# A change to a kernel

A Trainium2 kernel in raw Bass. Each change is traced through the code before it is run; then its result is given, and at the end why.

## The inputs

From the reference program:

~~~python
kernel_name = 'mk_conv_seq_d1_conv_nchw512_aa349c'
_drawn_inputs = setup_inputs
def setup_inputs(seed: int = 0):
    np.random.seed(seed)
    _w = jnp.asarray
    def _rec_inputs():
        import jax
        import jax.numpy as jnp
        _gk = jax.random.key(seed)
        x = -0.000125 + 0.9999 * jax.random.normal(jax.random.fold_in(_gk, 1), (4, 512, 128, 128), jnp.float32)
        return x
    x = _rec_inputs()
    def _L0_conv_setup():
        import jax, jax.numpy as jnp
        import numpy as np
        DIM = 512
        NB = 8
        BS = DIM // NB
        MODES = (64, 33)
        LAM = 0.01
        B, H, W = (4, 128, 128)
        def _complex_linear(zr, zi, wr, wi, br, bi):
            yr = jnp.einsum('bhwni,nij->bhwnj', zr, wr) - jnp.einsum('bhwni,nij->bhwnj', zi, wi) + br
            yi = jnp.einsum('bhwni,nij->bhwnj', zr, wi) + jnp.einsum('bhwni,nij->bhwnj', zi, wr) + bi
            return (yr, yi)
        def _softshrink(y, lam):
            return jnp.sign(y) * jnp.maximum(jnp.abs(y) - lam, 0.0)
        key = jax.random.key(seed)
        ks = jax.random.split(key, 10)
        f32 = jnp.float32
        return {'x': jax.random.normal(ks[0], (B, DIM, H, W), dtype=f32), 'w1_real': jax.random.normal(ks[1], (NB, BS, BS), dtype=f32) * 0.02, 'w1_imag': jax.random.normal(ks[2], (NB, BS, BS), dtype=f32) * 0.02, 'b1_real': jax.random.normal(ks[3], (NB, BS), dtype=f32) * 0.02, 'b1_imag': jax.random.normal(ks[4], (NB, BS), dtype=f32) * 0.02, 'w2_real': jax.random.normal(ks[5], (NB, BS, BS), dtype=f32) * 0.02, 'w2_imag': jax.random.normal(ks[6], (NB, BS, BS), dtype=f32) * 0.02, 'b2_real': jax.random.normal(ks[7], (NB, BS), dtype=f32) * 0.02, 'b2_imag': jax.random.normal(ks[8], (NB, BS), dtype=f32) * 0.02, 'fuse_w': jax.random.normal(ks[9], (DIM, DIM), dtype=f32) * 0.02}
    _L0_conv_all = _L0_conv_setup()
    _L0_conv_in = {k: v for k, v in _L0_conv_all.items() if k in ('w1_real', 'w1_imag', 'b1_real', 'b1_imag', 'w2_real', 'w2_imag', 'b2_real', 'b2_imag', 'fuse_w', )}
    del _L0_conv_all
    return {
        "x": x,
        "L0_conv_w1_real": _L0_conv_in["w1_real"],
        "L0_conv_w1_imag": _L0_conv_in["w1_imag"],
        "L0_conv_b1_real": _L0_conv_in["b1_real"],
        "L0_conv_b1_imag": _L0_conv_in["b1_imag"],
        "L0_conv_w2_real": _L0_conv_in["w2_real"],
        "L0_conv_w2_imag": _L0_conv_in["w2_imag"],
        "L0_conv_b2_real": _L0_conv_in["b2_real"],
        "L0_conv_b2_imag": _L0_conv_in["b2_imag"],
        "L0_conv_fuse_w": _L0_conv_in["fuse_w"],
    }
def setup_inputs(seed=0):
    import zlib
    import numpy as np
    out = dict(_drawn_inputs(seed))
    spreads = {}
    factors = {'L0_conv_w1_real': 8.0,
     'L0_conv_w1_imag': 8.0,
     'L0_conv_b1_real': 8.0,
     'L0_conv_b1_imag': 8.0,
     'L0_conv_w2_real': 8.0,
     'L0_conv_w2_imag': 8.0,
     'L0_conv_b2_real': 8.0,
     'L0_conv_b2_imag': 8.0}
    for name, (base, spread) in spreads.items():
        noise = np.random.default_rng([zlib.crc32(name.encode()), seed]).standard_normal(out[name].shape)
        drawn = base * np.exp(spread * noise) if base else spread * noise
        out[name] = jnp.asarray(drawn.astype(out[name].dtype))
    for name, factor in factors.items():
        out[name] = (out[name] * factor).astype(out[name].dtype)
    return out
~~~

## The kernel

This version passes the check below.

~~~python
import concourse.bass as bass
from concourse import mybir
from contextlib import ExitStack
B, C, H, W = 4, 512, 128, 128
NB, BS = 8, 64
KH, KW = 64, 33
LAM = 0.01
P = 128
CB = C // P
R2 = 2 * KW
SN = 96
NCONST = R2 + 6 * P
XB = 4
XH = 8
XE = 8
X_JOBS = H // XH
S1_JOBS = P // 8
S2_JOBS = (KW + 7) // 8
LN = 352
L_JOBS = KH * KW // LN
T_JOBS = 5
I1_KW = 3
I1_JOBS = KW // I1_KW
EG = [(0, 4), (4, 8), (8, 10), (10, 11)]
TH = 4
TP = TH * W
TILES = H // TH
UN = 4
X_LIST = [("x", j) for j in range(X_JOBS)]
def forward_list(with_next_x):
    xs = iter(X_LIST)
    def some_x(n):
        return [next(xs) for _ in range(n)] if with_next_x else []
    jobs = [("s1", j) for j in range(S1_JOBS)]
    jobs += some_x(1)
    for j in range(S2_JOBS):
        jobs += [("s2", j)] + some_x(1 if j == 0 else 2 if j < 4 else 0)
    layers = [("l1", 0)]
    for j in range(1, L_JOBS):
        layers += [("l1", j), ("l2", j - 1)]
    layers.append(("l2", L_JOBS - 1))
    for n, job in enumerate(layers):
        jobs += [job] + some_x(1 if n % 3 == 1 else 0)
        if job == ("l1", L_JOBS - 1):
            jobs += [("t", 0), ("t", 1)]
    jobs += [("i1", 0), ("i1", 1), ("i1", 2), ("t", 2), ("t", 3), ("i1", 3), ("i1", 4), ("t", 4)]
    for j in range(5, I1_JOBS):
        jobs += some_x(1 if j < 9 else 0) + [("i1", j)]
    return jobs + [("none", 0)] * (-len(jobs) % 4)
MIDDLE, LAST = forward_list(True), forward_list(False)
BEFORE = [[job for job in MIDDLE[n::4] if job[0] != "none"][-1] for n in range(4)]
assert all(stage in ("i1", "x") for stage, _ in BEFORE)
N_MIDDLE = sum(stage != "none" for stage, _ in MIDDLE)
N_IMAGE = X_JOBS + (CB - 1) * N_MIDDLE + sum(stage != "none" for stage, _ in LAST)
assert sum(job[0] == "x" for job in MIDDLE) == X_JOBS and N_IMAGE == CB * N_MIDDLE
def spectral_mix(nc, x, mlp, bias, fuse_t, const, out, spill):
    fp32 = mybir.dt.float32
    fp32r = mybir.dt.float32r
    ALU = mybir.AluOpType
    ACT = mybir.ActivationFunctionType
    x_rows = x.rearrange("b (k c) h w -> (b k) c h w", c=P)
    x_pix = x.rearrange("b (k c) h w -> b c k (h w)", c=P)
    out_pix = out.rearrange("b (k c) h w -> b c k (h w)", c=P)
    spill_r = spill.rearrange("b h m c -> b m h c")
    with ExitStack() as ctx:
        def sb(name, shape, dt=fp32):
            return ctx.enter_context(nc.sbuf_tensor(name, shape, dt))
        def sem(name):
            return ctx.enter_context(nc.semaphore(name))
        cst = sb("cst", [P, NCONST])
        f_w = cst[:, 0:SN]
        f_hr, f_hi, g_hr, g_hi, g_w, ident = [cst[:, R2 + P * n:R2 + P * (n + 1)] for n in range(6)]
        g_w = g_w[0:R2, :]
        fuse_hi = sb("fuse_hi", [P, CB, C], fp32r)
        fuse_lo = sb("fuse_lo", [P, CB, C], fp32r)
        mlp_w = sb("mlp_w", [P, 4, P])
        mlp_b = sb("mlp_b", [P, 4])
        zero = sb("zero", [P, 4, BS])
        xin = sb("xin", [P, XB, XH, W])
        big = sb("big", [P, P * P])
        xT = big[:, :].rearrange("p (h c) -> p h c", c=P)
        xt = big[:, 0:4 * CB * TP].rearrange("p (n k q) -> p n k q", n=4, k=CB)
        et = big[0:R2, 4 * CB * TP:6 * CB * TP].rearrange("p (n h c) -> p n h c", n=2, h=TH)
        ot = big[:, 6 * CB * TP:8 * CB * TP].rearrange("p (n k q) -> p n k q", n=2, k=CB)
        fuse_raw = big[:, 0:CB * C].rearrange("p (k o) -> p k o", k=CB)
        modes = sb("modes", [P, 2, KW * KH])
        modes_k = modes[:, :, :].rearrange("p g (m k) -> p g m k", k=KH)
        u = modes[:, :, :].rearrange("p g n -> p (g n)")[:, 0:2 * CB * TP].rearrange("p (n q) -> p n q", q=TP)
        hid = sb("hid", [P, 2, 2, LN])
        yt = sb("yt", [P, 2, 2, LN])
        clip = sb("clip", [P, 2, LN])
        ymz = sb("ymz", [P, 2, 2, LN])
        with nc.sbuf_tensor("fwd", [P, P * R2], fp32) as fwd:
            Bw = fwd[:, :].rearrange("p (c m) -> p c m", m=R2)
            V = fwd[:, 0:KW * P].rearrange("p (m c) -> p m c", c=P)
        u_hi = sb("u_hi", [P, 2, CB, TP], fp32r)
        u_lo = sb("u_lo", [P, 2, CB, TP], fp32r)
        sb("fwd_rest", [P, P * R2 - 4 * CB * TP])
        E = sb("E", [P, 2, KW, P])
        xearly = E[:, :, :, :].rearrange("p r m c -> p (r m c)")[:, 0:XE * XH * W].rearrange("p (n h w) -> p n h w", n=XE, h=XH)
        ps = ctx.enter_context(nc.psum_tensor("ps", [P, 8, 512], fp32))
        def bank(k, half):
            return ps[:, 2 * (k % 4) + half, :]
        def s1_out(k, half):
            return bank(k, half)[:, 0:4 * SN].rearrange("p (c m) -> p c m", m=SN)[:, :, 0:R2]
        def slot(k, p0):
            return ps[p0:p0 + 64, 2 * (k % 4):2 * (k % 4) + 2, :].rearrange("p a n -> p (a n)")
        fuse_in = sem("fuse_in")
        fuse_hi_ready, fuse_lo_ready = sem("fuse_hi_ready"), sem("fuse_lo_ready")
        zeroed = sem("zeroed")
        w_in, wneg_ready = sem("w_in"), sem("wneg_ready")
        xin_in = [sem(f"xin_in{n}") for n in range(XB)]
        xearly_in = [sem(f"xearly_in{n}") for n in range(XE)]
        job_done = sem("job_done")
        PER = {"x_act": X_JOBS, "x_dve": X_JOBS, "b_act": S1_JOBS, "b_dve": S1_JOBS, "z_act": S2_JOBS, "z_dve": S2_JOBS,
               "h_act": L_JOBS, "y_act": L_JOBS, "v_act": T_JOBS - 1, "v_dve": T_JOBS, "e_act": I1_JOBS, "e_dve": I1_JOBS}
        evac = {n: sem(n) for n in PER}
        CREDIT = {"e_act": I1_JOBS, "e_dve": I1_JOBS}
        clip_ready, ymz_ready, d_ready = sem("clip_ready"), sem("ymz_ready"), sem("d_ready")
        spilled = [sem(f"spilled{n}") for n in range(len(EG))]
        xt_in = [sem(f"xt_in{n}") for n in range(UN)]
        et_in = [sem(f"et_in{n}") for n in range(2)]
        et_first_in = sem("et_first_in")
        i2_done, mix_done = sem("i2_done"), sem("mix_done")
        u_ready, uhi_ready, ulo_ready, out_ready = sem("u_ready"), sem("uhi_ready"), sem("ulo_ready"), sem("out_ready")
        stored = [sem(f"stored{n}") for n in range(2)]
        block = ctx.enter_context(nc.Block())
        def tile_bodies(eng, body):
            body(0, True, False)
            with eng.Fori(1, TILES // UN - 1) as q:
                body(q, False, False)
            body(TILES // UN - 1, False, True)
        OT = 6 * CB * TP
        def output_stored(eng, b):
            for n in range(2):
                eng.wait_ge(stored[n], b * (TILES // 2 * 16) + 16)
        def constants_in(eng):
            for signal in spilled + stored:
                eng.wait_ge(signal, 16)
        def forward(eng, b, job):
            for k in range(len(X_LIST)):
                job(X_LIST, b * N_IMAGE, b, 0, k)
            with eng.Fori(0, CB - 1) as cb:
                for k in range(len(MIDDLE)):
                    job(MIDDLE, b * N_IMAGE + X_JOBS + cb * N_MIDDLE, b, cb, k)
            for k in range(len(LAST)):
                job(LAST, b * N_IMAGE + (X_JOBS + (CB - 1) * N_MIDDLE), b, CB - 1, k)
        X_FIRST = X_JOBS - XE
        X_IMAGE = X_FIRST + (CB - 1) * X_JOBS
        def x_counts(jobs):
            return 0 if jobs is X_LIST else X_JOBS
        @block.sync
        def _(sp):
            sp.dma_start(fuse_raw, fuse_t.rearrange("(k c) o -> c k o", c=P)).then_inc(fuse_in, 16)
            sp.wait_ge(fuse_in, 16)
            def load_rows(g, j):
                sp.dma_start(xin[:, j % XB, :, :], x_rows[g, :, j * XH:(j + 1) * XH, :]).then_inc(xin_in[j % XB], 16)
            with sp.Fori(0, B) as b:
                for j in range(XB):
                    load_rows(b * CB, j)
                for n in range(XE):
                    j = XB + n
                    sp.dma_start(xearly[:, n, :, :], x_rows[b * CB, :, j * XH:(j + 1) * XH, :]).then_inc(xearly_in[n], 16)
                for j in range(XB + XE, X_JOBS):
                    sp.wait_ge(job_done, b * N_IMAGE + (j - XB - XE + 1))
                    load_rows(b * CB, j)
                with sp.Fori(0, CB - 1) as cb:
                    for j in range(X_JOBS):
                        base = b * N_IMAGE + X_JOBS + cb * N_MIDDLE
                        if j < XB:
                            sp.wait_ge(job_done, base)
                        else:
                            sp.wait_ge(job_done, base + (MIDDLE.index(("x", j - XB)) + 1))
                        load_rows(b * CB + cb + 1, j)
                sp.wait_ge(job_done, b * N_IMAGE + (X_JOBS + (CB - 1) * N_MIDDLE + S1_JOBS))
                for n in range(UN):
                    sp.dma_start(xt[:, n, :, :], x_pix[b, :, :, n * TP:(n + 1) * TP]).then_inc(xt_in[n], 16)
                for n in range(len(EG)):
                    sp.wait_ge(spilled[n], b * (CB * 32) + ((CB - 1) * 32 + 16))
                sp.dma_start(et[:, 0, :, 0:C - P], spill_r[b, :, 0:TH, 0:C - P]).then_inc(et_first_in, 16)
                for n in range(len(EG)):
                    sp.wait_ge(spilled[n], b * (CB * 32) + (CB * 32 + 16))
                def load_tiles(q, first, last):
                    for n in range(UN):
                        m = (b * TILES) + (q * UN + n)
                        if not first:
                            sp.wait_ge(out_ready, m * CB - (UN - 1) * CB)
                            sp.dma_start(xt[:, n, :, :], x_pix[b, :, :, bass.ds(q * (UN * TP) + n * TP, TP)]).then_inc(xt_in[n], 16)
                        if not first or n >= 2:
                            sp.wait_ge(i2_done, m * CB - CB)
                        c = C - P if first and n == 0 else 0
                        sp.dma_start(et[:, n % 2, :, c:C], spill_r[b, :, bass.ds(q * (UN * TH) + n * TH, TH), c:C]).then_inc(et_in[n % 2], 16)
                tile_bodies(sp, load_tiles)
        @block.tensor
        def _(pe):
            mm = nc.tensor.matmul
            def taken(stage, j, x_before=0):
                n = j + 1
                return {"x": {"x_act": x_before + n, "x_dve": x_before + n}, "s1": {"b_act": n, "b_dve": n},
                        "s2": {"z_act": n, "z_dve": n}, "l1": {"h_act": n}, "l2": {"y_act": n},
                        "t": {"v_act": min(n, T_JOBS - 1), "v_dve": n}, "i1": {"e_act": n, "e_dve": n}, "none": {}}[stage]
            def forward_job(jobs, base, b, cb, k):
                stage, j = jobs[k]
                g = b * CB + cb
                if stage == "none":
                    return
                def wait_for(inputs):
                    before = {}
                    if k >= 4:
                        before = taken(*jobs[k - 4], x_counts(jobs))
                    elif jobs is not X_LIST and BEFORE[k][0] == "i1":
                        before = {name: n - I1_JOBS for name, n in taken(*BEFORE[k]).items()}
                    for name in {**before, **inputs}:
                        n = max(v[name] for v in (before, inputs) if name in v)
                        pe.wait_ge(evac[name], g * PER[name] + (CREDIT.get(name, 0) + n))
                if stage == "x":
                    wait_for({})
                    early = jobs is X_LIST and XB <= j < XB + XE
                    rows = xearly[:, j - XB, :, :] if early else xin[:, j % XB, :, :]
                    if early:
                        pe.wait_ge(xearly_in[j - XB], b * 16 + 16)
                    else:
                        before = b * (X_IMAGE // XB * 16) + (0 if jobs is X_LIST else X_FIRST // XB * 16)
                        n = (j // XB if jobs is not X_LIST or j < XB else (j - XE) // XB) + 1
                        if jobs is X_LIST:
                            pe.wait_ge(xin_in[j % XB], before + n * 16)
                        else:
                            pe.wait_ge(xin_in[j % XB], cb * (X_JOBS // XB * 16) + before + n * 16)
                    for i in range(XH):
                        last = nc.tensor.transpose(bank(k, i // 4)[:, (i % 4) * P:(i % 4 + 1) * P], rows[:, i, :], ident)
                elif stage == "s1":
                    wait_for({"x_act": X_JOBS, "x_dve": X_JOBS} if j == 0 else {})
                    for i in range(8):
                        last = mm(bank(k, i // 4)[:, (i % 4) * SN:(i % 4 + 1) * SN], xT[:, :, 8 * j + i], f_w, start=True, stop=True)
                elif stage == "s2":
                    wait_for(taken("s1", S1_JOBS - 1))
                    for i in range(min(8, KW - 8 * j)):
                        kw = 8 * j + i
                        o = bank(k, i // 4)[:, (i % 4) * P:(i % 4 + 1) * P]
                        mm(o, Bw[:, :, kw], f_hr, start=True, stop=False)
                        last = mm(o, Bw[:, :, KW + kw], f_hi, start=False, stop=True)
                elif stage == "l1":
                    wait_for(taken("s2", ((j + 1) * LN - 1) // KH // 8))
                    if j == 0:
                        pe.wait_ge(wneg_ready, g + 1)
                    for n in range(2):
                        last = mm(bank(k, n)[:, 0:LN], mlp_w[:, n, :], modes[:, n, j * LN:(j + 1) * LN], start=True, stop=True)
                elif stage == "l2":
                    wait_for(taken("l1", j))
                    for n in range(2):
                        last = mm(bank(k, n)[:, 0:LN], mlp_w[:, 2 + n, :], hid[:, j % 2, n, :], start=True, stop=True)
                elif stage == "t":
                    wait_for({})
                    if j % 2 == 0:
                        pe.wait_ge(d_ready, g * L_JOBS + -(-min(16 * (j // 2 + 1), KW) * KH // LN))
                    cols = [(j % 2, 16 * (j // 2) + 2 * i) for i in range(8)] if j < T_JOBS - 1 else [(0, KW - 2), (1, KW - 2)]
                    for i, (n, kw) in enumerate(cols):
                        last = nc.tensor.transpose(bank(k, i // 4)[:, (i % 4) * P:(i % 4 + 1) * P],
                                                   modes[:, n, kw * KH:(kw + 2) * KH], ident)
                else:
                    kw = I1_KW * j + I1_KW - 1
                    wait_for(taken("t", T_JOBS - 1 if kw == KW - 1 else 2 * (kw // 16) + 1))
                    v = V[:, I1_KW * j:I1_KW * (j + 1), :]
                    mm(bank(k, 0)[:, 0:I1_KW * P], g_hr, v, start=True, stop=True)
                    last = mm(bank(k, 1)[:, 0:I1_KW * P], g_hi, v, start=True, stop=True)
                last.then_inc(job_done, 1)
            constants_in(pe)
            with pe.Fori(0, B) as b:
                forward(pe, b, forward_job)
                for name in ("e_act", "e_dve"):
                    pe.wait_ge(evac[name], b * (CB * I1_JOBS) + (CREDIT[name] + CB * I1_JOBS))
                def inverse_w(m, n, first, blocks=range(CB)):
                    if blocks.stop == CB:
                        pe.wait_ge(et_in[n % 2], m * 8 + (16 if n % 2 == 0 else 8))
                    else:
                        pe.wait_ge(et_first_in, b * 16 + 16)
                    for k in blocks:
                        if not first:
                            pe.wait_ge(u_ready, m * CB - (CB - 1 - k))
                        for h in range(TH):
                            last = mm(ps[:, k, h * W:(h + 1) * W], et[:, n % 2, h, k * P:(k + 1) * P], g_w, start=True, stop=True)
                        last.then_inc(i2_done, 1)
                def mix(n, o, k):
                    w_hi, w_lo = fuse_hi[:, k, o * P:(o + 1) * P], fuse_lo[:, k, o * P:(o + 1) * P]
                    mm(ps[:, CB + o, :], w_hi, u_hi[:, n % 2, k, :], start=(k == 0), stop=False)
                    mm(ps[:, CB + o, :], w_hi, u_lo[:, n % 2, k, :], start=False, stop=False)
                    return mm(ps[:, CB + o, :], w_lo, u_hi[:, n % 2, k, :], start=False, stop=(k == CB - 1))
                def parts_ready(m, k):
                    pe.wait_ge(uhi_ready, m * CB + (k + 1))
                    pe.wait_ge(ulo_ready, m * CB + (k + 1))
                def mix_tiles(q, first, last_body):
                    for n in range(UN):
                        m = (b * TILES) + (q * UN + n)
                        if not (last_body and n == UN - 1):
                            inverse_w(m + 1, n + 1, False)
                        for o in range(CB):
                            if first and n == 0:
                                if o == 0:
                                    parts_ready(m, CB - 1)
                                mix(n, o, CB - 1).then_inc(mix_done, 1)
                                continue
                            pe.wait_ge(out_ready, m * CB - (CB - 1 - o))
                            for k in range(CB):
                                if o == 0:
                                    parts_ready(m, k)
                                last = mix(n, o, k)
                            last.then_inc(mix_done, 1)
                inverse_w(b * TILES, 0, True, range(CB - 1))
                pe.wait_ge(evac["e_act"], CREDIT["e_act"])
                pe.wait_ge(evac["e_dve"], CREDIT["e_dve"])
                pe.wait_ge(fuse_hi_ready, 1)
                pe.wait_ge(fuse_lo_ready, 1)
                for k in range(CB - 1):
                    parts_ready(b * TILES, k)
                    for o in range(CB):
                        mix(0, o, k)
                inverse_w(b * TILES, 0, True, range(CB - 1, CB))
                tile_bodies(pe, mix_tiles)
                pe.wait_ge(out_ready, (b + 1) * (TILES * CB))
        @block.scalar
        def _(act):
            copy = nc.scalar.activation
            def forward_job(jobs, base, b, cb, k):
                stage, j = jobs[k]
                g = b * CB + cb
                if stage == "none":
                    return
                act.wait_ge(job_done, base + (k + 1))
                if stage == "x":
                    if jobs is X_LIST and XH * (j + 1) * P > OT and XH * j * P <= OT:
                        output_stored(act, b)
                    copy(xT[:, XH * j:XH * j + 4, :], bank(k, 0), ACT.Copy).then_inc(evac["x_act"], 1)
                elif stage == "s1":
                    copy(Bw[:, 8 * j:8 * j + 4, :], s1_out(k, 0), ACT.Copy).then_inc(evac["b_act"], 1)
                elif stage == "s2":
                    z = slot(k, 0).rearrange("p (m r h) -> p r m h", r=2, h=KH)
                    n = min(8, KW - 8 * j)
                    copy(modes_k[0:64, 0, 8 * j:8 * j + n, :], z[:, 0, 0:n, :], ACT.Copy)
                    copy(modes_k[64:128, 0, 8 * j:8 * j + n, :], z[:, 1, 0:n, :], ACT.Copy).then_inc(evac["z_act"], 1)
                elif stage == "l1":
                    copy(hid[:, j % 2, 0, :], bank(k, 0)[:, 0:LN], ACT.Gelu, bias=mlp_b[:, 0:1])
                    copy(hid[:, j % 2, 1, :], bank(k, 1)[:, 0:LN], ACT.Gelu, bias=mlp_b[:, 1:2]).then_inc(evac["h_act"], 1)
                elif stage == "l2":
                    if j >= 2:
                        act.wait_ge(clip_ready, g * L_JOBS + (j - 1))
                        act.wait_ge(ymz_ready, g * L_JOBS + (j - 1))
                    copy(yt[:, j % 2, 0, :], bank(k, 0)[:, 0:LN], ACT.Identity, bias=mlp_b[:, 2:3])
                    copy(yt[:, j % 2, 1, :], bank(k, 1)[:, 0:LN], ACT.Identity, bias=mlp_b[:, 3:4]).then_inc(evac["y_act"], 1)
                elif stage == "t":
                    if j < T_JOBS - 1:
                        m, n = 16 * (j // 2), BS * (j % 2)
                        d = slot(k, 0).rearrange("p (i r c) -> p i r c", r=2, c=BS)
                        copy(V[0:64, m:m + 16:2, n:n + BS], d[:, :, 0, :], ACT.Copy)
                        copy(V[64:128, m:m + 16:2, n:n + BS], d[:, :, 1, :], ACT.Copy).then_inc(evac["v_act"], 1)
                else:
                    for n, (lo, _) in enumerate(EG):
                        if j == lo:
                            act.wait_ge(spilled[n], g * 32 + 16)
                    copy(E[:, 0, I1_KW * j:I1_KW * (j + 1), :], bank(k, 0)[:, 0:I1_KW * P], ACT.Copy).then_inc(evac["e_act"], 1)
            act.wait_ge(fuse_in, 16)
            copy(fuse_hi[:, 0:1, :], fuse_raw[:, 0:1, :], ACT.Copy).then_inc(evac["e_act"], CREDIT["e_act"])
            copy(fuse_hi[:, 1:CB, :], fuse_raw[:, 1:CB, :], ACT.Copy).then_inc(fuse_hi_ready, 1)
            act.wait_ge(evac["e_dve"], CREDIT["e_dve"])
            act.wait_ge(fuse_lo_ready, 1)
            with act.Fori(0, B) as b:
                forward(act, b, forward_job)
                def upper_u(m, n, reused):
                    for k in range(CB):
                        act.wait_ge(u_ready, m * CB + (k + 1))
                        if reused:
                            act.wait_ge(mix_done, m * CB - CB)
                        copy(u_hi[:, n % 2, k, :], u[:, (n % 2) * CB + k, :], ACT.Copy).then_inc(uhi_ready, 1)
                upper_u(b * TILES, 0, False)
                def tiles(q, first, last_body):
                    for n in range(UN):
                        m = (b * TILES) + (q * UN + n)
                        if not (last_body and n == UN - 1):
                            upper_u(m + 1, n + 1, not (first and n == 0))
                tile_bodies(act, tiles)
                act.wait_ge(out_ready, (b + 1) * (TILES * CB))
        @block.vector
        def _(dve):
            copy = nc.vector.tensor_copy
            def forward_job(jobs, base, b, cb, k):
                stage, j = jobs[k]
                g = b * CB + cb
                if stage in ("none", "l1"):
                    return
                if stage == "l2":
                    dve.wait_ge(evac["y_act"], g * L_JOBS + (j + 1))
                    if j:
                        dve.wait_ge(d_ready, g * L_JOBS + j)
                    nc.vector.tensor_scalar(clip[:, :, :], yt[:, j % 2, :, :], -LAM, LAM, ALU.max, ALU.min).then_inc(clip_ready, 1)
                    dve.wait_ge(clip_ready, g * L_JOBS + (j + 1))
                    dve.wait_ge(ymz_ready, g * L_JOBS + (j + 1))
                    nc.vector.tensor_tensor(modes[:, :, j * LN:(j + 1) * LN], ymz[:, j % 2, :, :], clip[:, :, :],
                                            ALU.subtract).then_inc(d_ready, 1)
                    return
                dve.wait_ge(job_done, base + (k + 1))
                if stage == "x":
                    if jobs is X_LIST and XH * (j + 1) * P > OT and XH * j * P <= OT:
                        output_stored(dve, b)
                    copy(xT[:, XH * j + 4:XH * j + 8, :], bank(k, 1)).then_inc(evac["x_dve"], 1)
                elif stage == "s1":
                    copy(Bw[:, 8 * j + 4:8 * j + 8, :], s1_out(k, 1)).then_inc(evac["b_dve"], 1)
                elif stage == "s2":
                    z = slot(k, 64).rearrange("p (m r h) -> p r m h", r=2, h=KH)
                    n = min(8, KW - 8 * j)
                    copy(modes_k[0:64, 1, 8 * j:8 * j + n, :], z[:, 0, 0:n, :])
                    copy(modes_k[64:128, 1, 8 * j:8 * j + n, :], z[:, 1, 0:n, :]).then_inc(evac["z_dve"], 1)
                elif stage == "t":
                    d = slot(k, 64).rearrange("p (i r c) -> p i r c", r=2, c=BS)
                    if j < T_JOBS - 1:
                        m, n = 16 * (j // 2), BS * (j % 2)
                        copy(V[0:64, m + 1:m + 16:2, n:n + BS], d[:, :, 0, :])
                        copy(V[64:128, m + 1:m + 16:2, n:n + BS], d[:, :, 1, :]).then_inc(evac["v_dve"], 1)
                    else:
                        v = V[:, KW - 1, :].rearrange("p (i c) -> p i c", c=BS)
                        copy(v[0:64], d[:, 0:2, 0, :])
                        copy(v[64:128], d[:, 0:2, 1, :]).then_inc(evac["v_dve"], 1)
                else:
                    for n, (lo, _) in enumerate(EG):
                        if j == lo:
                            dve.wait_ge(spilled[n], g * 32 + 16)
                    copy(E[:, 1, I1_KW * j:I1_KW * (j + 1), :], bank(k, 1)[:, 0:I1_KW * P]).then_inc(evac["e_dve"], 1)
            dve.wait_ge(fuse_hi_ready, 1)
            dve.wait_ge(evac["e_act"], CREDIT["e_act"])
            for part, signal, n in ((slice(0, 1), evac["e_dve"], CREDIT["e_dve"]), (slice(1, CB), fuse_lo_ready, 1)):
                nc.vector.tensor_tensor(fuse_lo[:, part, :], fuse_raw[:, part, :], fuse_hi[:, part, :].bitcast(fp32),
                                        ALU.subtract).then_inc(signal, n)
            dve.wait_ge(evac["e_dve"], CREDIT["e_dve"])
            dve.wait_ge(fuse_lo_ready, 1)
            with dve.Fori(0, B) as b:
                forward(dve, b, forward_job)
                def form_u(m, q16, n, reused, blocks=range(CB)):
                    dve.wait_ge(xt_in[n % UN], b * (TILES // UN * 16) + q16)
                    for k in blocks:
                        dve.wait_ge(i2_done, m * CB + (k + 1))
                        if reused:
                            dve.wait_ge(uhi_ready, m * CB - (2 * CB - 1 - k))
                            dve.wait_ge(ulo_ready, m * CB - (2 * CB - 1 - k))
                        nc.vector.tensor_tensor(u[:, (n % 2) * CB + k, :], ps[:, k, :], xt[:, n % UN, k, :], ALU.add).then_inc(u_ready, 1)
                    for k in blocks:
                        dve.wait_ge(uhi_ready, m * CB + (k + 1))
                        if reused:
                            dve.wait_ge(mix_done, m * CB - CB)
                        nc.vector.tensor_tensor(u_lo[:, n % 2, k, :], u[:, (n % 2) * CB + k, :], u_hi[:, n % 2, k, :].bitcast(fp32),
                                                ALU.subtract).then_inc(ulo_ready, 1)
                form_u(b * TILES, 16, 0, False, range(CB - 1))
                form_u(b * TILES, 16, 0, False, range(CB - 1, CB))
                def tiles(q, first, last_body):
                    for n in range(UN):
                        m = (b * TILES) + (q * UN + n)
                        if not (last_body and n == UN - 1):
                            form_u(m + 1, q * 16 + (16 if n < UN - 1 else 32), n + 1, not (first and n == 0))
                        if not first or n >= 2:
                            dve.wait_ge(stored[n % 2], m * 8 + (16 if n % 2 == 0 else 8))
                        for o in range(CB):
                            dve.wait_ge(mix_done, m * CB + (o + 1))
                            nc.vector.tensor_tensor(ot[:, n % 2, o, :], ps[:, CB + o, :], xt[:, n, o, :], ALU.add).then_inc(out_ready, 1)
                tile_bodies(dve, tiles)
                dve.wait_ge(out_ready, (b + 1) * (TILES * CB))
        @block.gpsimd
        def _(pool):
            parts = len(spilled + stored)
            for n, signal in enumerate(spilled + stored):
                part = slice(n * NCONST // parts, (n + 1) * NCONST // parts)
                pool.dma_start(cst[:, part], const[:, part]).then_inc(signal, 16)
            nc.gpsimd.memset(zero[:, :, :], 0.0).then_inc(zeroed, 1)
            pool.wait_ge(zeroed, 1)
            with pool.Fori(0, B) as b:
                with pool.Fori(0, CB) as cb:
                    g = b * CB + cb
                    pool.dma_start(mlp_w[:, :, :], mlp[cb, :, :, :]).then_inc(w_in, 16)
                    pool.dma_start(mlp_b[:, :], bias[cb, :, :]).then_inc(w_in, 16)
                    pool.wait_ge(w_in, g * 32 + 32)
                    nc.gpsimd.tensor_tensor(mlp_w[64:128, :, 0:BS], zero[64:128, :, :], mlp_w[64:128, :, 0:BS],
                                            ALU.subtract).then_inc(wneg_ready, 1)
                    for j in range(L_JOBS):
                        pool.wait_ge(evac["y_act"], g * L_JOBS + (j + 1))
                        if j >= 2:
                            pool.wait_ge(d_ready, g * L_JOBS + (j - 1))
                        nc.gpsimd.tensor_tensor(ymz[:, j % 2, :, :], yt[:, j % 2, :, :], modes[:, :, j * LN:(j + 1) * LN],
                                                ALU.subtract).then_inc(ymz_ready, 1)
                    for n, (lo, hi) in enumerate(EG):
                        for name in ("e_act", "e_dve"):
                            pool.wait_ge(evac[name], g * I1_JOBS + (CREDIT[name] + hi))
                        for ri in range(2):
                            pool.dma_start(spill[b, :, ri * KW + I1_KW * lo:ri * KW + I1_KW * hi, bass.ds(cb * P, P)],
                                           E[:, ri, I1_KW * lo:I1_KW * hi, :]).then_inc(spilled[n], 16)
                def tiles(q, first, last_body):
                    for n in range(UN):
                        m = (b * TILES) + (q * UN + n)
                        pool.wait_ge(out_ready, m * CB + CB)
                        pool.dma_start(out_pix[b, :, :, bass.ds(q * (UN * TP) + n * TP, TP)], ot[:, n % 2, :, :]).then_inc(stored[n % 2], 16)
                tile_bodies(pool, tiles)
            for n in range(2):
                pool.wait_ge(stored[n], 16 + B * TILES // 2 * 16)
def transform_constants():
    import numpy as np
    t = 2 * np.pi * np.outer(np.arange(H), np.arange(KH)) / H
    f = 2 * np.pi * np.outer(np.arange(W), np.arange(KW)) / W
    ck = np.where(np.arange(KW) == 0, 1.0, 2.0)[None, :]
    g_w = np.zeros((P, W))
    g_w[0:R2] = np.concatenate([(ck * np.cos(f)).T, -(ck * np.sin(f)).T], 0) / H
    parts = [np.concatenate([np.cos(f), -np.sin(f)], 1) / W,
             np.concatenate([np.cos(t), -np.sin(t)], 1), np.concatenate([np.sin(t), np.cos(t)], 1),
             np.concatenate([np.cos(t).T, -np.sin(t).T], 0), np.concatenate([np.sin(t).T, np.cos(t).T], 0),
             g_w, np.eye(P)]
    return np.concatenate(parts, 1).astype(np.float32)
def kernel(x, L0_conv_w1_real, L0_conv_w1_imag, L0_conv_b1_real, L0_conv_b1_imag,
           L0_conv_w2_real, L0_conv_w2_imag, L0_conv_b2_real, L0_conv_b2_imag, L0_conv_fuse_w):
    import numpy as np
    import concourse.bacc as bacc
    from concourse.bass_utils import run_bass_kernel_spmd
    def stacked(wr, wi):
        wr, wi = np.asarray(wr), np.asarray(wi)
        return np.concatenate([np.concatenate([wr, wi], 2), np.concatenate([wi, wr], 2)], 1)
    layers = [stacked(L0_conv_w1_real, L0_conv_w1_imag), stacked(L0_conv_w2_real, L0_conv_w2_imag)]
    mlp = np.stack([w.reshape(CB, 2, P, P) for w in layers], 1).transpose(0, 3, 1, 2, 4).reshape(CB, P, 4, P)
    biases = [np.concatenate([np.asarray(r), np.asarray(i)], 1) for r, i in
              ((L0_conv_b1_real, L0_conv_b1_imag), (L0_conv_b2_real, L0_conv_b2_imag))]
    bias = np.stack([v.reshape(CB, 2, P) for v in biases], 1).transpose(0, 3, 1, 2).reshape(CB, P, 4)
    arrays = {"x": x, "mlp": mlp, "bias": bias, "fuse_t": np.asarray(L0_conv_fuse_w).T, "const": transform_constants()}
    arrays = {n: np.ascontiguousarray(a) for n, a in arrays.items()}
    nc = bacc.Bacc("TRN2", target_bir_lowering=False, num_devices=1)
    aps = [nc.dram_tensor(n, a.shape, mybir.dt.float32, kind="ExternalInput").ap() for n, a in arrays.items()]
    out = nc.dram_tensor("out", (B, C, H, W), mybir.dt.float32, kind="ExternalOutput").ap()
    spill = nc.dram_tensor("spill", (B, H, R2, C), mybir.dt.float32, kind="Internal").ap()
    spectral_mix(nc, *aps, out, spill)
    r = run_bass_kernel_spmd(nc, [arrays], core_ids=[0])
    return r.results[0]["out"]
~~~

## The check

Each version is built for the chip and then run in the instruction-level simulator with its race detector on. The run must end, and the outputs must be finite and agree with the reference within bounds. A version can fail by a data race, a semaphore race, a deadlock, NaN or inf, wrong values, a read of memory that it has not written, or a refusal by the build. The simulator fills memory that was never written with NaN and refuses most reads of bytes that still belong to an earlier tile.

## Change 1, to the kernel above

~~~diff
--- before.py
+++ after.py
@@ -46,7 +46,9 @@
     jobs += [("i1", 0), ("i1", 1), ("i1", 2), ("t", 2), ("t", 3), ("i1", 3), ("i1", 4), ("t", 4)]
     for j in range(5, I1_JOBS):
         jobs += some_x(1 if j < 9 else 0) + [("i1", j)]
-    return jobs + [("none", 0)] * (-len(jobs) % 4)
+    for n in range(-len(jobs) % 4):
+        jobs.insert(jobs.index(("s2", n)) + 1, ("none", 0))
+    return jobs
 MIDDLE, LAST = forward_list(True), forward_list(False)
 BEFORE = [[job for job in MIDDLE[n::4] if job[0] != "none"][-1] for n in range(4)]
 assert all(stage in ("i1", "x") for stage, _ in BEFORE)
@@ -207,7 +209,7 @@
                 def wait_for(inputs):
                     before = {}
                     if k >= 4:
-                        before = taken(*jobs[k - 4], x_counts(jobs))
+                        before = taken(*next(jobs[i] for i in range(k - 4, -1, -4) if jobs[i][0] != "none"), x_counts(jobs))
                     elif jobs is not X_LIST and BEFORE[k][0] == "i1":
                         before = {name: n - I1_JOBS for name, n in taken(*BEFORE[k]).items()}
                     for name in {**before, **inputs}:
~~~

### Trace

1. The hunks.
- Hunk 1, `forward_list`: the padding `("none", 0)` entries move from the end of the list to just after `("s2", 0)`, `("s2", 1)`, `("s2", 2)`. This alters every later index `k`, hence bank pairs `k % 4`, `job_done` thresholds `base + (k + 1)`, `BEFORE`, and the sync engine's `MIDDLE.index(...) + 1`.
- Hunk 2, `wait_for` on PE: the previous occupant of a bank pair is the nearest non-none job at k-4, k-8, and so on. This touches `evac` waits only.

2. Lengths. S1_JOBS 16, S2_JOBS 5, L_JOBS 6, T_JOBS 5, I1_JOBS 11, X_JOBS 16. MIDDLE has 16+5+12+5+11+16 = 65 real jobs, so three nones and length 68. LAST has 49, so also three. N_IMAGE = 16+3·65+49 = 260 = 4·65, and that assertion holds. MIDDLE now ends x15 (64), i1 8, i1 9, i1 10 (67), so BEFORE is x, i1, i1, i1 and its assertion holds. The build gets past Python here.

3. MIDDLE indices: s1 at 0-15, x0 16, s2 0 at 17, none 18, x1 19, s2 1 at 20, none 21, x2 22, x3 23, s2 2 at 24, none 25, x4 26, x5 27, s2 3 at 28, x6 29, x7 30, s2 4 at 31, l1 0 at 32, l1 1 at 33, x8 34, l2 0 at 35.

4. Does hunk 2 keep bank reuse ordered? At k=22 the entry at 18 is none and the walk stops at 14 (s1), the last user of pair 2. At k=29, 25 and 21 are none and it reaches 17 (s2 0), the last user of pair 1. For k=0, `BEFORE[0]` is an x, but s1 0 waits for all `x_act` and `x_dve`. Every pair reuse has its evacuation wait, so `jobs[i][0] != "none"` closes this for PSUM.

5. What do the consumers wait for? PE does `last.then_inc(job_done, 1)` only for real jobs; a none returns first. After k=17 the count is base+18, equal to k+1. After k=19 it is base+19, while ScalarE and VectorE run `act.wait_ge(job_done, base + (k + 1))`, that is base+20. After none 21 the shortfall is two, after none 25 it is three. From k=26 on, the evacuation of job k needs PE to have completed job k+3.

6. Is the threshold merely late, or circular? Walk with cb=0, b=0, base 16.
- x1 (19) needs base+20, met after PE k=20; PE 20 needs only s1 evacuations and x0's.
- PE 23 needs x1 evacuated: met. PE 24 needs s2 1 evacuated, threshold base+21, met after k=22.
- x2 (22) needs base+23, met after k=24; PE 26 then goes.
- PE 27 needs x3, threshold base+24, met after 26. PE 28 needs s2 2, base+25, met after 27.
- PE 30 needs x4, base+27, met after 29. PE 31 needs x5, base+28, met after 30. PE 32 needs s2 3, base+29, met after 31.
- l1 0 (32) also needs s2 0: 351//64//8 = 0. l1 1 needs s2 1. Both are evacuated.
- PE 34 (x8) needs x7, base+31, met after 33.
The distance of four minus a shortfall of three just fits ordinary bank reuse.

7. Do the x loads stop it earlier? x8 needs its reload of `xin` slot 0, which waits for `MIDDLE.index(("x", 4)) + 1` = 27, reached after k=29. x6 waits for 23, reached after 24. x7 waits for 24, reached after 26. No stop there.

8. PE 35, l2 0: `wait_for(taken("l1", j))` demands `h_act` ≥ 1 for g=0. The only increment for that is ScalarE's evacuation of l1 0 at k=32, behind `act.wait_ge(job_done, base + 33)`. After PE finishes k=34 the count is 34+1-3 = 32, so base+32. The 33rd increment comes from k=35 itself. PE waits for `h_act`, ScalarE waits for `job_done`, and PE is the only engine that raises `job_done`. The cycle is closed on every schedule.

9. Could an earlier race be found first? All consumer and reload thresholds are at or above the true count of the job they serve, so each read still follows its matmul and each `xin` overwrite follows its transposes. `xT` is rewritten by x0 only after k=16, beyond all s1 reads. The first X_LIST pass has no nones and its counts are unchanged. Nothing runs too early before the stop.

10. Forecast: the sole certain fault is the circular wait at l2 0 of the first channel block, between `job_done` base+33 and `h_act` 1. The run should stop there in a deadlock, before any output is stored.

Verdict before the run: it deadlocks (chance of passing: 2 in 100).

### Result

The version deadlocked.

~~~text
DeadlockException: Deadlock detected!
simulate(): machine quiescent with 17 timeline(s) still parked — deadlock:
  Core 0: PE waits for ACT, ACT waits for PE.
  The program has branches, so an instruction said to be still to come may never run.
  Core 0: PE is stuck at I-1238 (Matmult, kernel.py:253): h_act (Sem125) is 0 and must be >= 1. ACT I-3521 (Activation, kernel.py:344) would add 1, but comes 1 instruction after I-3520, where ACT is stuck; 11 more instructions would add to it.
  Core 0: ACT is stuck at I-3520 (Activation, kernel.py:343): job_done (Sem118) is 48 and must be >= 49. PE I-596 (Matmult, kernel.py:232) adds 1 on each pass of its loop, and PE is stuck in that loop at I-1238; 129 more instructions would add to it.
  Core 0: DVE is stuck at I-4502 (TensorCopy, kernel.py:405): job_done (Sem118) is 
~~~

## Trying a fix

Step 8 found it: PE waits for `h_act` 1, ACT for `job_done` 49, which is base 16 plus 33, while PE has given 48. The repair must count real jobs in ACT's and DVE's thresholds; `sp`'s `MIDDLE.index` threshold has the same slip. The DVE line is cut.

~~~diff
--- before.py
+++ after.py
@@ -53,4 +53,6 @@
 BEFORE = [[job for job in MIDDLE[n::4] if job[0] != "none"][-1] for n in range(4)]
 assert all(stage in ("i1", "x") for stage, _ in BEFORE)
+def jobs_through(jobs, k):
+    return sum(stage != "none" for stage, _ in jobs[:k + 1])
 N_MIDDLE = sum(stage != "none" for stage, _ in MIDDLE)
 N_IMAGE = X_JOBS + (CB - 1) * N_MIDDLE + sum(stage != "none" for stage, _ in LAST)
@@ -173,5 +175,5 @@
                             sp.wait_ge(job_done, base)
                         else:
-                            sp.wait_ge(job_done, base + (MIDDLE.index(("x", j - XB)) + 1))
+                            sp.wait_ge(job_done, base + jobs_through(MIDDLE, MIDDLE.index(("x", j - XB))))
                         load_rows(b * CB + cb + 1, j)
                 sp.wait_ge(job_done, b * N_IMAGE + (X_JOBS + (CB - 1) * N_MIDDLE + S1_JOBS))
@@ -328,5 +330,5 @@
                 if stage == "none":
                     return
-                act.wait_ge(job_done, base + (k + 1))
+                act.wait_ge(job_done, base + jobs_through(jobs, k))
                 if stage == "x":
                     if jobs is X_LIST and XH * (j + 1) * P > OT and XH * j * P <= OT:
@@ -399,5 +401,5 @@
                                             ALU.subtract).then_inc(d_ready, 1)
                     return
-                dve.wait_ge(job_done, base + (k + 1))
+                dve.wait_ge(job_done, base + jobs_through(jobs, k))
                 if stage == "x":
                     if jobs is X_LIST and XH * (j + 1) * P > OT and XH * j * P <= OT:
~~~

Each evacuation and each `xin` reload now waits for exactly the increment of its own job, so l1 0 is released at 46 and l2 0 can follow. The thresholds become lower, and one count too few would race. PE raises the count once per real job in list order, so they are exact. The moved bank pairs remain guarded by the backward walk, `BEFORE` and s1 0's wait for all `x_act` and `x_dve`. A second fault appears unlikely. Chance of passing: 94 in 100.

The patched version passed the check.

The run confirms that waits on the count of real jobs let the kernel end with values in bounds; the patched version was not run on a chip. The patch cures the fault and keeps the moved padding. The `sp` hunk was not tested alone. The forecast's "exactly the increment of its own job" is false for `xin` reloads: a later channel block's reload j waits for `("x", j - XB)`, or for `base` when `j < XB`.

## Why change 1 failed

A threshold must cover the job whose result is used, and PE must be able to reach it before PE needs what the waiting engine does next. Both follow from the code, where PE returns from a `none` before its increment, so that a `none` adds nothing to `job_done`. In the passing kernel every `none` was at the end of the list, so `k + 1` equalled the number of real jobs. The same waits would hang a chip: the Trainium skill's "Debugging Trainium Hangs" names unsatisfiable semaphore waits as a cause of hangs.

The trace in hindsight. Step 8 decided the case and holds. Steps 5 and 6 prepared it by showing a shortfall of three that ordinary bank reuse, four jobs apart, could still absorb; the recount of those thresholds agrees. The result bears out that nothing is caught before `("l2", 0)`. Step 4's claim that the walk back over `none` keeps bank reuse ordered is supported by the patched version, which keeps that line unchanged and passed. The trace named no second fault, and none showed.

To carry over. When placeholder entries move into the middle of a job list, compare every wait threshold formed from the list position with the increments that the producer really makes, and test any excess against the nearest consumer-to-producer dependence, not only against the bank reuse distance.
